# A change to a kernel

A Trainium2 kernel in raw Bass. Each change is traced through the code before it is run; then its result is given, and at the end why.

## The inputs

The reference program's inputs, by name, type and shape:

~~~text
L0_attn_a_hidden_states: float32 [2, 512, 512]
L0_attn_a_q_codes: int32 [512, 4096]
L0_attn_a_q_scales: float32 [4, 4096]
L0_attn_a_k_codes: int32 [512, 1024]
L0_attn_a_k_scales: float32 [4, 1024]
L0_attn_a_v_codes: int32 [512, 1024]
L0_attn_a_v_scales: float32 [4, 1024]
L0_attn_a_o_codes: int32 [4096, 512]
L0_attn_a_o_scales: float32 [32, 512]
L0_attn_b_Wq: float32 [512, 512]
L0_attn_b_Wk: float32 [512, 128]
L0_attn_b_Wv: float32 [512, 128]
L0_attn_b_Wo: float32 [512, 512]
L0_ffn_gate_w: float32 [8, 512]
L0_ffn_lora_A: float32 [8, 64, 512]
L0_ffn_lora_B: float32 [8, 512, 64]
~~~

## The kernel

This version passes the check below. Parts that the changes do not touch are left out, as marked.

~~~python
from contextlib import ExitStack
import numpy as np
import concourse.bass as bass
from concourse import mybir
F32 = mybir.dt.float32
F16 = mybir.dt.float16
BF16 = mybir.dt.bfloat16
I32 = mybir.dt.int32
U32 = mybir.dt.uint32
ALU = mybir.AluOpType
ACT = mybir.ActivationFunctionType
AX = mybir.AxisListType.X
P = 128
B, S, D = 2, 512, 512
TOK = B * S
NT = TOK // P
ST = S // P
KT = D // P
EPS = 1e-5
A_HEADS, KV_HEADS, A_HD = 32, 8, 128
GROUP = A_HEADS // KV_HEADS
B_HEADS, B_HD = 32, 16
B_ST = 4 * B_HD
B_VD = B_HD + 1
# ... lines 25 to 43 left out
FIRST_CODES = ("k", "q0", "q3", "q1", "q2", "v")
FIRST_HIGH = ("k", "q0", "q1", "q3", "q2", "v")
FIRST_POOL = ("k", "q0", "q1", "q2", "v")
PROJ = [("k", 0), ("q", 0), ("q", 1), ("q", 2), ("q", 3), ("v", 0), ("k", 1), ("q", 4), ("q", 5), ("q", 6), ("v", 1),
        ("q", 7)]
PROJ_AT = {name: i for i, name in enumerate(PROJ)}
V_AT = [PROJ_AT["v", b] for b in range(B)]
ROT_AT = [i for i, (n, _) in enumerate(PROJ) if n != "v"]
ROT_OF = {idx: u for u, idx in enumerate(ROT_AT)}
RING_BANKS = (4, 5, 6, 7)
AHEAD = [("k", 0), ("q", 0), ("q", 1)]
RING = [("q", 2), ("cc", 6), ("oo", 3),
        ("q", 3), ("cc", 7), ("v", 0),
        ("k", 1), ("q", 4), ("c", 0), ("oo", 4),
        ("q", 5), ("c", 1), ("oo", 5), ("oo", 6),
        ("q", 6), ("c", 2), ("oo", 7), ("v", 1),
        ("q", 7), ("c", 3), ("n", ("k", 0)),
        ("n", ("q", 0)), ("c", 4), ("o", 0), ("o", 1),
        ("n", ("q", 1)), ("c", 5), ("o", 2)]
# ... lines 63 to 70 stand in the diff
PEAK_BANK = 5
CTX_BANK = 5
SETS = 2 * KV_HEADS
BOTH = 2
SET_STEPS = ((0, 3), (0, 2), (BOTH, 1), (1, 3), (1, 2))
CTX_STEPS = SETS - 3
B_STEPS = [(_q, _c, _i) for _q in range(2) for _c, _i in SET_STEPS]
for _q in range(SETS - 1):
    B_STEPS += [(_q + 2, _c, _i) for _c, _i in SET_STEPS[:4] if _q + 2 < SETS]
    B_STEPS += [(_q - 2, "ctx", 0)] if _q >= 2 else []
    B_STEPS += [(_q + 2, _c, _i) for _c, _i in SET_STEPS[4:] if _q + 2 < SETS]
STEP_AT = {step: i for i, step in enumerate(B_STEPS)}
LAST_OF = {0: (BOTH, 1), 1: (1, 2)}
KEY_BANKS = (4, 6, 7)
EARLY = 5
B_MASK_W, B_MASK = 0, 2 * P
B_CONSTS = 3 * P
MAX_AT = 3 * B_HD
MAX_DN, MAX_W = 2.0 ** -15, -2.0 ** 15
# ... lines 90 to 93 left out
W_COLS = {"lora_a": KT * EXPERTS * RANK, "lora_b": KT * D, "b_q": KT * D, "b_kv": KT * 2 * KV_HEADS * B_HD,
          "b_o": KT * D, "gate": KT * EXPERTS}
# ... lines 96 to 109 left out
def ring_holder(kind, k, place):
    i = ring_place(kind, k) - 4
    while i >= -28:
        held, back = RING[i % 28], i < 0
        before = held[0] in ("cc", "oo")
        if place == "start":
            there = not back and held[0] == "n"
        elif place == "first":
            there = held[0] == "n" if back else not before
        elif place == "last":
            there = back or held[0] != "n"
        elif place == "tail":
# ... lines 122 to 128 left out
def build(nc, t_in, out):
    ctx = ExitStack()
    with ctx:
# ... lines 132 to 135 left out
        banks = ctx.enter_context(nc.psum_tensor("bank", [P, 8, 512], F32))
        bank = [banks[:, i] for i in range(8)]
        x = sb("x", [P, NT, D], F32)
        xt = sb("xt", [P, 2, KT, TOK], F16)
        xt_hi, xt_lo = xt[:, 0], xt[:, 1]
        xn = sb("xn", [P, 2, D], F32)
        rows = sb("rows", [P, 2, 2, D], F16)
# ... lines 143 to 199 left out
        kvcode = sa("kvcode", [P, 2, KT, P], I32)
        kvcode_f = kvcode[:].bitcast(F32)
        kvscale = sa("kvscale", [P, 2, KT, P], F32)
        qcode = sa("qcode", [P, KT, 512], I32)
        qcode_f = qcode[:].bitcast(F32)
        qscale = sa("qscale", [P, KT, 512], F32)
        cos_a = sa("cos_a", [P, S], F32)
        sin_a = sa("sin_a", [P, S], F32)
        wq_hi = sa("wq_hi", [P, KT, 512], F16)
        wq_lo = sa("wq_lo", [P, KT, 512], F16)
        wkv_hi = sa("wkv_hi", [P, 2, KT, P], F16)
        wkv_lo = sa("wkv_lo", [P, 2, KT, P], F16)
# ... lines 212 to 266 left out
        m_turned = rows
# ... lines 268 to 286 left out
        ln_stat, ln_rstd, xn_ready, xt_ps, xthi_done, xt_done = (sem(n) for n in (
            "ln_stat", "ln_rstd", "xn_ready", "xt_ps", "xthi_done", "xt_done"))
# ... lines 289 to 299 left out
        d_turned, d_rows = ([sem(f"{n}{i}") for i in range(2)] for n in ("d_turned", "d_rows"))
        ctx_ps, ctxhi_done, ctx_done, o_ps, o_added = (sem(n) for n in (
            "ctx_ps", "ctxhi_done", "ctx_done", "o_ps", "o_added"))
        g_ps, dif_done, ex_done, gate_step, h_ps, h_done, hs_done, mt_ps, mthi_done, mt_done, y_ps, y_added = (
            sem(n) for n in ("g_ps", "dif_done", "ex_done", "gate_step", "h_ps", "h_done", "hs_done",
                             "mt_ps", "mthi_done", "mt_done", "y_ps", "y_added"))
# ... lines 306 to 315 left out
                             "bctxt", "bctx_ps", "bctx"))
        def load_codes(eng, n, j):
            if n == "kv":
                for i, m in enumerate(n):
                    eng.dma_start(kvcode[:, i], t_in[f"{m}_codes"][bass.ds(j, 1)].rearrange("o p g n -> (o p) g n")
                                  ).then_inc(d_code[n], 16)
            else:
                eng.dma_start({"q": qcode, "o": ocode}[n][:],
                              t_in[f"{n}_codes"][bass.ds(j, 1)].rearrange("o p g n -> (o p) g n")
                              ).then_inc(d_code[n], 16)
        def load_scales(eng, n, j):
            if n == "kv":
                for i, m in enumerate(n):
                    eng.dma_start(kvscale[:, i].rearrange("p g n -> p (g n)"),
                                  t_in[f"{m}_scales"][bass.ds(j * 512, 512)].partition_broadcast(P)).then_inc(d_wscale[n], 16)
            else:
                eng.dma_start({"q": qscale, "o": oscale}[n][:].rearrange("p g n -> p (g n)"),
                              t_in[f"{n}_scales"][bass.ds(j * 2048, 2048)].partition_broadcast(P)).then_inc(d_wscale[n], 16)
        def m_place(ph, t):
# ... lines 335 to 341 stand in the diff
        def _(sp):
            x_in = t_in["x"].rearrange("b s d -> (b s) d").rearrange("(t p) d -> p t d", p=P)
            sp.dma_start(scn, t_in["scales"]).then_inc(d_scale, 16)
            sp.dma_start(ident[:], t_in["ident"]).then_inc(d_ident, 16)
            for t in range(ST):
                sp.dma_start(x[:, t], x_in[:, t]).then_inc(d_x[t], 16)
            load_codes(sp, "q", 0)
            load_scales(sp, "q", 0)
            for dst, src in ((cos_a, "cos_a"), (sin_a, "sin_a"), (mask_f, "mask")):
                sp.dma_start(dst[:], t_in[src]).then_inc(d_const, 16)
            sp.dma_start(x[:, ST:NT, :], x_in[:, ST:NT, :]).then_inc(d_x[ST], 16)
            load_codes(sp, "o", 0)
            load_scales(sp, "o", 0)
            for dst, src in ((cos_b, "cos_b"), (sin_b, "sin_b")):
                sp.dma_start(dst[:], t_in[src]).then_inc(d_table, 16)
            sp.dma_start(sel_f[:], t_in["sel"]).then_inc(d_sel, 16)
            def turn_head(j, s, first):
                sp.wait_ge(plo_done, 32 * j + 4 * s + 4)
                if not (first and s < 2):
                    sp.wait_ge(ctx_ps, 8 * j + s - 1)
                sp.dma_start_transpose(p_turned[:, s % 2], p_row[:, s % 2].rearrange("p c n -> p (c n)")
                                       ).then_inc(d_turned[s % 2], 16)
# ... lines 364 to 373 stand in the diff
                if t >= 3:
                    sp.wait_ge(y_ps, 2 * NT * ph + t - 2)
                elif ph:
                    sp.wait_ge(y_ps, 2 * NT * ph)
# ... lines 378 to 384 stand in the diff
                sp.wait_ge(bq_lo, t + 1)
                sp.dma_start_transpose(qt_b[:, :, t * P:(t + 1) * P], q_stack[:, t % 2]).then_inc(d_q[t % 2], 16)
            def turn_keys(t):
                sp.wait_ge(bk_lo, t + 1)
                sp.dma_start_transpose(kt_b[:, :, t * P:(t + 1) * P], k_stack[:, t % 2]).then_inc(d_k[t % 2], 16)
            def turn_max(q, c):
# ... lines 391 to 396 stand in the diff
                j, b = set_place(q)
                sp.wait_ge(d_mturn[c], 16 * (q + 1))
                for f in range(2):
                    two = slice(f * P // 2 + MAX_AT, f * P // 2 + MAX_AT + 2)
                    sp.dma_start(qt_b[two, 2 * j + c, b * S:(b + 1) * S], m_turned[two, q % 2, c]
                                 ).then_inc(d_mrows[c][q % 2], 16)
            sp.wait_ge(stacks_set, 2)
            for t in range(NT - 2):
                turn_queries(t)
                turn_keys(t)
            turn_max(0, 0)
            place_max(0, 0)
            turn_max(0, 1)
            place_max(0, 1)
            turn_max(1, 0)
            turn_queries(NT - 2)
            place_max(1, 0)
            turn_max(1, 1)
            turn_queries(NT - 1)
            place_max(1, 1)
            turn_max(2, 0)
            turn_max(2, 1)
            place_max(2, 0)
            place_max(2, 1)
            for q in range(3, SETS):
                turn_max(q, 0)
                turn_max(q, 1)
                place_max(q, 0)
                place_max(q, 1)
# ... lines 426 to 432 stand in the diff
            for t in range(NT):
                if t + 3 < NT:
                    turn_hidden(1, t + 3)
                sp.wait_ge(y_added, NT + B * ST + t + 1)
                sp.dma_start(o_out[:, t, :], x[:, t, :]).then_inc(d_out, 16)
            sp.wait_ge(d_out, 16 * NT)
        @block.gpsimd
        def _(pool):
            pool.memset(minus_half[:], -0.5).then_inc(consts, 1)
            pool.memset(one[:], 1.0).then_inc(consts, 1)
            pool.memset(ones_q[:], 1.0).then_inc(consts, 1)
            pool.iota(iota_e[:], pattern=[[1, EXPERTS]], base=0, channel_multiplier=0,
                      allow_small_or_imprecise_dtypes=True).then_inc(consts, 1)
            pool.memset(mask_w[:, 0:S - P], 0.0).then_inc(consts, 1)
            pool.wait_ge(consts, 4)
            def ln_rsqrt(c, t):
                pool.wait_ge(ln_stat, 3 * (NT * c + t) + 3)
                pool.tensor_tensor(rstd[:, t:t + 1], mv[:, t, 1:2], minus_half[:], ALU.pow).then_inc(ln_rstd, 1)
            def dequant(n, code, scale, hi, lo):
# ... lines 452 to 598 left out
            def weighted(ph):
                for t in range(NT):
                    if t % HALF == 0:
                        pool.wait_ge(wfull_done, 2 * ph + t // HALF + 1)
# ... lines 603 to 683 left out
                if t == NT - 2:
                    pool.wait_ge(zeros_done, 5)
                    b_split(0, 0)
                queries_low(t)
            keys_low(NT - 1)
            b_split(1, 0)
            b_split(1, 1)
            for q in range(SETS):
                if q + 2 < SETS:
                    b_split(q + 2, 0)
                b_keep(q, 0, 6)
                b_keep(q, 1, 8)
                if q + 2 < SETS:
                    b_split(q + 2, 1)
                b_keep(q, 2, LOADS)
                b_keep(q, 3, LOADS)
            for t in range(NT):
                ln_rsqrt(3, t)
            weighted(1)
# ... lines 703 to 715 stand in the diff
                act.wait_ge(loaded, count)
                for i, m in enumerate(n):
                    c = QUANT.index(m)
                    src, dst = (code[:, i], code_f[:, i]) if n == "kv" else (code[:], code_f[:])
                    last = act.activation(dst.rearrange("p a b -> p (a b)"), src.rearrange("p a b -> p (a b)"),
                                          ACT.Identity, bias=eight_q[:, c:c + 1], scale=inv_q[:, c:c + 1])
                last.then_inc(done, 1)
            def first_codes(name):
                c = QUANT.index(name[0])
                if name in ("k", "v"):
                    i = 0 if name == "k" else 1
                    src, dst = kvcode[:, i], kvcode_f[:, i]
                    act.wait_ge(d_code["kv"], 32)
                else:
                    h = slice(int(name[1]) * P, (int(name[1]) + 1) * P)
                    src, dst = qcode[:, :, h], qcode_f[:, :, h]
                    act.wait_ge(d_code["q"], 16)
                act.activation(dst, src, ACT.Identity, bias=eight_q[:, c:c + 1], scale=inv_q[:, c:c + 1]
                               ).then_inc(code_first, 1)
# ... lines 735 to 746 left out
            def act_norm(t):
                act.wait_ge(shift_ready, t - ST + 1)
                act.wait_ge(xt_ps, t - 1)
                act.activation(xn[:, t % 2], x[:, t], ACT.Identity, bias=ln_shift[:, t - ST:t - ST + 1],
# ... lines 751 to 757 left out
            ln_hi(0, 0)
            first_high("k")
            first_codes("q0")
            ln_hi(0, 1)
            first_codes("q3")
            ln_hi(0, 2)
            first_codes("q1")
            ln_hi(0, 3)
# ... lines 766 to 790 left out
            def b_exps(q, which):
                home = GROUP * ((q + 1) % 2)
                for i in which:
                    if q == 1 and i == 0:
                        act.wait_ge(bq_lo, NT)
                    if q == 1 and i == 5:
                        act.wait_ge(d_q[0], 16 * HALF)
                        act.wait_ge(d_q[1], 16 * HALF)
# ... lines 799 to 841 left out
            def group(j, first, last):
# ... lines 843 to 848 left out
                if first:
                    ln_hi(0, ST + 2)
# ... lines 851 to 854 left out
                if first:
                    ln_hi(0, ST + 3)
# ... lines 857 to 902 left out
            ln_hi(0, ST)
# ... lines 904 to 907 left out
            ln_hi(0, ST + 1)
# ... lines 909 to 925 left out
            row_hi(1, 0)
            row_hi(1, 1)
            ctx_high(KV_HEADS - 1, "cc", 7)
            row_hi(1, 2)
            w_scale("lora_b")
            row_hi(1, 3)
            w_high("lora_b")
            row_hi(1, ST)
# ... lines 934 to 944 left out
            def gate_exp(ph, h):
                ts = slice(h * HALF, (h + 1) * HALF)
                act.wait_ge(dif_done, 2 * ph + h + 1)
                act.activation(ex[:, ts], dif[:, ts], ACT.Exp, scale=c_gate[:, 0:1]).then_inc(ex_done, 1)
            def h_out(ph, t):
                act.wait_ge(h_ps, NT * ph + t + 1)
                act.activation(hidden[:, t], bank[t % 2][:], ACT.Copy).then_inc(h_done, 1)
            def experts(ph):
                c = 1 + 2 * ph
                for t in range(3):
                    h_out(ph, t)
                    row_hi(c, 5 + t)
                h_out(ph, 3)
                gate_exp(ph, 0)
                h_out(ph, 4)
                h_out(ph, 5)
                rows_high(ph, 0)
                h_out(ph, 6)
                rows_high(ph, 1)
                gate_exp(ph, 1)
                h_out(ph, NT - 1)
# ... lines 966 to 973 stand in the diff
                act.wait_ge(bk_mul, t + 1)
                act.activation(heads_v(bv, t), bank[6 + t % 2][:, P:2 * P].rearrange("p (h d) -> p h d", d=B_HD),
                               ACT.Copy, scale=PROJ_DN_B).then_inc(bv_done, 1)
                act.wait_ge(bq_rot, t + 1)
                if t >= 2:
                    act.wait_ge(d_q[t % 2], 16 * (t // 2))
                st = q_stack[:, i2].rearrange("p (h a e d) -> p h a e d", h=B_HEADS, a=2, e=2)
                rq = rq1[:, i2].rearrange("p (h d) -> p h d", d=B_HD).unsqueeze(2)
                act.activation(st[:, :, 0], rq.broadcast_to([P, B_HEADS, 2, B_HD]), ACT.Copy).then_inc(bq_hi, 1)
                act.wait_ge(bk_rot, t + 1)
                if t >= 2:
                    act.wait_ge(d_k[t % 2], 16 * (t // 2))
# ... lines 986 to 997 stand in the diff
                if 1 <= q <= SETS:
                    b_ctx_out(q - 1)
                if q < SETS:
                    b_exps(q, range(LOADS - 2, LOADS))
            row_hi(3, 0)
            m_high(NT + ST, 1.0)
            m_high(NT + ST + 1, 1.0)
            row_hi(3, 1)
            m_high(NT + ST + 2, 1.0)
            m_high(NT + ST + 3, 1.0)
            row_hi(3, 2)
            row_hi(3, 3)
            row_hi(3, 4)
            experts(1)
        @block.tensor
        def _(pe):
            def three(out_ap, a_hi, a_lo, b_hi, b_lo, k, n, stop=True):
                pe.matmul(out_ap, a_hi, b_hi, start=(k == 0), stop=False)
                pe.matmul(out_ap, a_hi, b_lo, start=False, stop=False)
                return pe.matmul(out_ap, a_lo, b_hi, start=False, stop=(stop and k == n - 1))
            def ln_t(c, t):
                pe.wait_ge(xn_ready, NT * c + t + 1)
# ... lines 1020 to 1026 stand in the diff
                for _ in range(n):
                    pe.matmul(bank[k][:, 0:S - P], mask_w[:, 0:P], mask_w[:, 0:S - P], start=True, stop=True)
            pe.wait_ge(d_ident, 16)
            pe.wait_ge(amaxq_done, 4)
            pe.transpose(bank[2][0:4, 0:P], amax_q[:], ident[:]).then_inc(redq, 1)
            pe.wait_ge(consts, 4)
            pe.wait_ge(top_done, 4)
            pe.matmul(bank[3][:, 0:4], ones_q[:], diag_q[:], start=True, stop=True).then_inc(redq, 1)
            pe.wait_ge(consts, 5)
            keep_busy(4, 12)
            for t in range(ST):
                ln_t(0, t)
                keep_busy(4, 2 if t < ST - 1 else 4)
            pe.wait_ge(xt_done, ST)
            def ring_wait(j, kind, k, place):
                held = ring_holder(kind, k, place)
                if held is None or place == "start" and (kind, k) == ("q", 1):
                    return
                name, i, back = held
                if name in ("c", "cc"):
                    pe.wait_ge(ctx_done, 8 * (j - back - (name == "cc")) + i + 1)
                elif name in ("o", "oo"):
                    pe.wait_ge(o_added, NT * (j - back - (name == "oo")) + i + 1)
                elif name == "n":
# ... lines 1051 to 1053 left out
            def project(j, kind, s, place):
# ... lines 1055 to 1066 left out
                if (kind, s) == ("k", 1) and place == "first":
                    pe.wait_ge(xt_done, NT)
                if kind == "v":
                    for t in range(ST):
                        c0 = (b * ST + t) * P
                        for g in range(KT):
                            mm = three(o_ap[:, t * P:(t + 1) * P], xt_hi[:, g, c0:c0 + P], xt_lo[:, g, c0:c0 + P],
                                       wkv_hi[:, 1, g], wkv_lo[:, 1, g], g, KT)
                else:
                    for g in range(KT):
# ... lines 1077 to 1079 left out
                        mm = three(o_ap[:], a_hi, a_lo, xt_hi[:, g, cols], xt_lo[:, g, cols], g, KT)
                mm.then_inc(proj_ps, 1)
            def scores(j, s, first, zeros_to=None):
# ... lines 1083 to 1089 left out
                for i in A_ORDER:
# ... lines 1091 to 1104 left out
                    mm = pe.matmul(o_ap, q_lo[:, s, qs], k_hi[:, b, 0:w], start=False, stop=True)
                    if i != 0:
                        mm.then_inc(s_ps, 1)
            def a_pv(j, kind, s, ring_j, place):
# ... lines 1109 to 1114 left out
                for kt in range(ST):
# ... lines 1116 to 1123 left out
                    mm = pe.matmul(o_ap, v_lo[:, b, vs], hi, start=False, stop=(kt == ST - 1))
                mm.then_inc(ctx_ps, 1)
            def a_out(j, half, kind, t, ring_j, place):
# ... lines 1127 to 1132 left out
                for hh in range(GROUP):
                    mm = three(bank[ring_bank(kind, t)][:], ctx_hi[:, b * GROUP + hh, ts],
                               ctx_lo[:, b * GROUP + hh, ts], wo_hi[:, half, hh], wo_lo[:, half, hh], hh, GROUP)
                mm.then_inc(o_ps, 1)
            def tail_out(t, heads):
# ... lines 1138 to 1144 left out
                for hh in heads:
                    mm = three(bank[TAIL_BANK[t]][:], ctx_hi[:, b * GROUP + hh, ts], ctx_lo[:, b * GROUP + hh, ts],
                               wo_hi[:, 1, hh], wo_lo[:, 1, hh], hh, GROUP)
                if heads[-1] == GROUP - 1:
                    mm.then_inc(o_ps, 1)
# ... lines 1150 to 1209 left out
            def first_group():
                scores(0, 0, True)
                project(0, "q", 3, "first")
                ln_t(0, ST + 2)
                keep_busy(5, 6)
                pe.wait_ge(xt_done, ST + 2)
                scores(0, 1, True, zeros_to=5)
                ln_t(0, ST + 3)
# ... lines 1218 to 1250 left out
            ln_t(0, ST)
            project(0, "q", 2, "first")
            ln_t(0, ST + 1)
# ... lines 1254 to 1259 left out
            def turn(m, src, ready, count):
# ... lines 1261 to 1264 left out
                for k in range(KT):
                    mm = pe.transpose(bk[:, k * P:(k + 1) * P], src[:, k * P:(k + 1) * P], ident[:])
                mm.then_inc(mt_ps, 1)
            def second(m, name, first=True, last=True):
                wh = w_hi[name][:].rearrange("p (k n) -> p k n", k=KT)
                wl = w_lo[name][:].rearrange("p (k n) -> p k n", k=KT)
# ... lines 1271 to 1280 left out
                for k in range(0 if first else KT // 2, KT if last else KT // 2):
                    ks = slice(k * P, (k + 1) * P)
                    mm = three(bank[y_bank(m)][:], mt[:, place, 0, ks], mt[:, place, 1, ks], wh[:, k], wl[:, k], k, KT)
                if last:
                    mm.then_inc(y_ps, 1)
            def wide(out_ap, t, name, n, ks=range(KT)):
                wh = w_hi[name][:].rearrange("p (k n) -> p k n", k=KT)
                wl = w_lo[name][:].rearrange("p (k n) -> p k n", k=KT)
                ts = slice(t * P, (t + 1) * P)
                for k in ks:
                    mm = three(out_ap, xt_hi[:, k, ts], xt_lo[:, k, ts], wh[:, k], wl[:, k], k, KT)
                return mm
            def experts(ph):
# ... lines 1294 to 1298 left out
                for t in range(NT):
                    if t == NT - 1 and ph == 0:
                        pe.wait_ge(redw[1], 3)
                        pe.transpose(bank[PEAK_BANK][:, P:P + 3], w_peaks[0:3], ident[0:3, 0:3]).then_inc(redw[1], 1)
                    pe.wait_ge(d_rows[t % 2], rows_landed(c, t))
                    if t == 1 and ph == 0:
                        pe.wait_ge(o_added, NT * (KV_HEADS - 1) + 6)
                    if t == NT - 3 and ph == 0:
                        pe.wait_ge(amaxw_done[1], 3)
                        pe.transpose(bank[PEAK_BANK][0:3, 0:P], amax_w[:, 3:6], ident[:]).then_inc(redw[1], 1)
                    if t == HALF:
                        if ph == 0:
                            pe.wait_ge(o_added, NT * KV_HEADS)
                        else:
                            pe.wait_ge(y_added, 2 * NT)
                    e0 = t % HALF * EXPERTS
                    wide(bank[GATE_BANK[ph][t // HALF]][:, e0:e0 + EXPERTS], t, "gate", EXPERTS).then_inc(g_ps, 1)
                    if t >= 2:
                        pe.wait_ge(h_done, f0 + t - 1)
                    wide(bank[t % 2][:], t, "lora_a", D).then_inc(h_ps, 1)
# ... lines 1319 to 1329 stand in the diff
                    w = B_MASK_W + n * P
                    m = B_MASK + n * P // 2
                    for f in range(2):
                        rows = slice(f * P // 2, (f + 1) * P // 2)
                        mm = pe.matmul(out_at[f][:, n * P // 2:(n + 1) * P // 2], sel[rows, w:w + P],
                                       sel[rows, m:m + P // 2], start=False, stop=(n == 1))
                return mm
            def b_scores(q, c, i):
                j, b = set_place(q)
                at = STEP_AT[q, c, i]
                if j == 0 and i == 3 and c == 0:
                    for i2 in range(2):
                        pe.wait_ge(d_q[i2], 16 * ST // 2 * (b + 1))
                        pe.wait_ge(d_k[i2], 16 * ST // 2 * (b + 1))
                if at >= 2:
                    pe.wait_ge(bs_read, at - 1)
                pieces = {1: ((0, 1, 0), (1, 1, 2 * P)), 2: ((c, 2, P), (c, 0, 0)), 3: ((c, 3, 0),)}[i]
                for pair, ti, o in pieces:
                    for f in range(2):
                        rows = slice(f * P // 2, (f + 1) * P // 2)
                        pe.matmul(bank[step_bank(at) + f][:, o:o + (ti + 1) * P],
                                  qt_b[rows, 2 * j + pair, b * S + ti * P:b * S + (ti + 1) * P],
                                  kt_b[rows, j, b * S:b * S + (ti + 1) * P], start=True, stop=False)
                    mm = b_mask([bank[step_bank(at) + f][:, o + ti * P:o + (ti + 1) * P] for f in range(2)])
                mm.then_inc(bs_ps, 1)
            def b_keys(q, step):
                j, b = set_place(q)
                load = LOADS * q + 2 * step
                heads = range(2)
                out_at = [key_bank(load + f) for f in heads]
                if load >= 2:
                    pe.wait_ge(bexp, load - 1)
                if step in (0, 2):
                    pe.wait_ge(d_mrows[step // 2][q % 2], 32 * (q // 2 + 1))
                if load == 0:
                    pe.wait_ge(bs_read, EARLY)
                if step == 4:
                    pieces = ((0, 2, 0), (1, 2, 2 * P))
                else:
                    c = step // 2
                    pieces = ((c, 1, 0), (c, 3, 3 * P)) if step % 2 else ((c, 0, 0),)
                for c, kt, o in pieces:
                    for f in heads:
                        rows = slice(f * P // 2, (f + 1) * P // 2)
                        mm = pe.matmul(out_at[f][:, o:o + S - kt * P], kt_b[rows, j, b * S + kt * P:b * S + (kt + 1) * P],
                                       qt_b[rows, 2 * j + c, b * S + kt * P:(b + 1) * S], start=True, stop=True)
                mm.then_inc(bk_ps, 2)
# ... lines 1377 to 1383 stand in the diff
                if last:
                    mm.then_inc(bq_ps, 1)
            def project_kv(t):
                if t < 2:
                    pe.wait_ge(y_added, NT - 1 + t)
                else:
                    pe.wait_ge(bv_done, t - 1)
# ... lines 1391 to 1397 stand in the diff
            b_scores(0, 0, 3)
            project_q(NT - 2, first=False)
            pe.wait_ge(xt_done, NT * 3)
            b_scores(0, 0, 2)
            project_kv(NT - 2)
            b_scores(0, BOTH, 1)
            project_q(NT - 1, last=False)
            b_scores(0, 1, 3)
            project_q(NT - 1, first=False)
            b_scores(0, 1, 2)
            project_kv(NT - 1)
            b_scores(1, 0, 3)
            pe.wait_ge(bq_mul, NT)
            b_scores(1, 0, 2)
            pe.wait_ge(bs_read, EARLY)
            keep_busy(CTX_BANK, 4)
            b_scores(1, BOTH, 1)
            keep_busy(CTX_BANK, 5)
            pe.wait_ge(bv_done, NT)
# ... lines 1417 to 1422 left out
            def b_pv(quad, kt):
# ... lines 1424 to 1431 left out
                for hh in range(GROUP):
                    rows = slice(hh * P // GROUP, (hh + 1) * P // GROUP)
                    mm = pe.matmul(bank[CTX_BANK][rows, kt * P:S], bv[:, b * ST + kt, j * B_VD:j * B_VD + P // GROUP],
                                   pt[:, GROUP * ((quad + 1) % 2) + hh, T_OFF[kt]:T_OFF[kt] + w], start=(kt == 0),
                                   stop=(kt == ST - 1))
                if kt == ST - 1:
                    mm.then_inc(bctxt_ps, 1)
            def b_ctx_turn(quad):
                pe.wait_ge(bctxt, quad + 1)
                to, turned = bank[ctx_bank(quad)], bctx_ps
                if quad < CTX_STEPS:
                    at = STEP_AT[quad, "ctx", 0]
                    pe.wait_ge(bs_read, at - 1)
                    to, turned = bank[step_bank(at)], bs_ps
                if quad == SETS - 2:
                    pe.wait_ge(bexp, SPARE_LOAD + 1)
                for t in range(ST):
                    mm = pe.transpose(to[:, t * P:(t + 1) * P], hs[:, quad % 2, t * P:(t + 1) * P], ident[:])
                mm.then_inc(turned, 1)
# ... lines 1451 to 1519 left out
        @block.vector
        def _(dve):
            def power_of_two(value, inv, c, red, done, largest, steps):
                dve.wait_ge(red, steps)
                dve.tensor_scalar(value[:, c], largest, 1e-30, None, ALU.max).then_inc(red, 1)
                dve.wait_ge(red, steps + 1)
                dve.tensor_single_scalar(value[:, c].bitcast(U32), value[:, c].bitcast(U32), 0x7F800000,
                                         ALU.bitwise_and).then_inc(red, 1)
                dve.wait_ge(red, steps + 2)
                dve.reciprocal(inv[:, c], value[:, c]).then_inc(red, 1)
                dve.wait_ge(red, steps + 3)
                dve.tensor_scalar(inv[:, c], inv[:, c], W_UP, None, ALU.mult).then_inc(done, 1)
                dve.wait_ge(done, 1)
            def ln_stats(c, t):
                i = 3 * (NT * c + t)
                dve.bn_stats(bn[:, t], x[:, t]).then_inc(ln_stat, 1)
                dve.wait_ge(ln_stat, i + 1)
                dve.bn_aggr(mv[:, t], bn[:, t]).then_inc(ln_stat, 1)
                dve.wait_ge(ln_stat, i + 2)
# ... lines 1539 to 1550 stand in the diff
                dve.wait_ge(xthi_done, NT * c + t + 1)
                dve.scalar_tensor_tensor(out=rows[:, t % 2, 1], in0=bank[XN_BANK[c][t % 2]][:], scalar=X_UP,
                                         in1=rows[:, t % 2, 0], op0=ALU.mult, op1=ALU.subtract).then_inc(xt_done, 1)
# ... lines 1554 to 1560 stand in the diff
                dve.wait_ge(ln_rstd, t + 1)
                dve.tensor_scalar(ln_shift[:, t - ST:t - ST + 1], mv[:, t, 0:1], rstd[:, t:t + 1], -1.0, ALU.mult,
                                  ALU.mult).then_inc(shift_ready, 1)
            off = 0
            dve.wait_ge(d_scale, 16)
            for i, n in enumerate(QUANT):
                w = QUANT_COLS[n]
                dve.tensor_reduce(amax_q[:, i:i + 1], scn[:, off:off + w], AX, ALU.max,
                                  apply_absolute_value=True).then_inc(amaxq_done, 1)
                off += w
            dve.wait_ge(redq, 1)
            dve.tensor_reduce(top_q[:], bank[2][0:4, 0:P], AX, ALU.max).then_inc(top_done, 1)
            dve.wait_ge(top_done, 1)
            dve.tensor_scalar(top_q[:], top_q[:], 1e-30, None, ALU.max).then_inc(top_done, 1)
            dve.wait_ge(top_done, 2)
            dve.tensor_single_scalar(top_q[:].bitcast(U32), top_q[:].bitcast(U32), 0x7F800000, ALU.bitwise_and
                                     ).then_inc(top_done, 1)
            dve.wait_ge(top_done, 3)
            dve.tensor_scalar(diag_q[:], ident[0:4, 0:4], top_q[:, 0:1], None, ALU.mult).then_inc(top_done, 1)
# ... lines 1580 to 1591 left out
            for t in range(2, ST):
                dve.wait_ge(d_x[t], 16)
                ln_stats(0, t)
                ln_norm(0, t - 2)
            for t in range(2, ST):
                ln_lo(0, t - 2)
                ln_norm(0, t)
            for t in range(2, ST):
                ln_lo(0, t)
# ... lines 1601 to 1692 left out
            def group(j, first, last):
                a_max(j, 0)
                if first:
                    ln_stats(0, ST + 3)
                    ln_lo(0, ST)
                    ln_lo(0, ST + 1)
# ... lines 1699 to 1701 left out
                if first:
                    ln_factor(ST + 3)
                    ln_lo(0, ST + 2)
# ... lines 1705 to 1707 left out
                if first:
                    ln_lo(0, ST + 3)
# ... lines 1710 to 1792 left out
            ln_norm(1, 0)
            ln_norm(1, 1)
            row_lo(1, 0)
            row_lo(1, 1)
            ctx_low(KV_HEADS - 1, "cc", 7)
            o_add(KV_HEADS - 1, "oo", 3, True)
            ln_norm(1, 2)
            row_lo(1, 2)
            o_add(KV_HEADS - 1, "oo", 4, True)
            ln_norm(1, 3)
            o_add(KV_HEADS - 1, "oo", 5, True)
            row_lo(1, 3)
            o_add(KV_HEADS - 1, "oo", 6, True)
            ln_norm(1, 4)
            o_add(KV_HEADS - 1, "oo", 7, True)
            row_lo(1, 4)
            ln_norm(1, 5)
            ln_norm(1, 6)
            w_largest("b_o")
            row_lo(1, 5)
            w_largest("b_kv")
            row_lo(1, 6)
            ln_norm(1, 7)
            row_lo(1, 7)
# ... lines 1817 to 1825 left out
            pair = [P, HALF, TOP_K]
            all_e = [P, HALF, TOP_K, EXPERTS]
            def gate_choice(ph, h):
                ts = slice(h * HALF, (h + 1) * HALF)
                tiles = range(h * HALF, (h + 1) * HALF)
                dve.wait_ge(g_ps, NT * ph + (h + 1) * HALF)
                step(dve.tensor_copy(lg[:, ts], bank[GATE_BANK[ph][h]][:, 0:HALF * EXPERTS].rearrange(
                    "p (t e) -> p t e", t=HALF)))
# ... lines 1834 to 1844 left out
            def gate_weights(ph, h):
                ts = slice(h * HALF, (h + 1) * HALF)
# ... lines 1847 to 1865 left out
                                         op0=ALU.mult, op1=ALU.add).then_inc(y_added, 1)
            def y_stats(m, t, factor, after):
                y_add(m, t, factor)
                dve.wait_ge(y_added, m + 1)
                ln_stats(after, t)
            def experts(ph):
                m0 = ph * 2 * NT
                gate_choice(ph, 0)
                gate_weights(ph, 0)
                if ph == 0:
                    w_factors(1)
                rows_low(ph, 0)
                rows_low(ph, 1)
                gate_choice(ph, 1)
                gate_weights(ph, 1)
                rows_low(ph, 2)
                for t in range(NT):
                    if t + 3 < NT:
                        rows_low(ph, t + 3)
# ... lines 1885 to 1897 stand in the diff
            def rope_products(src, o1, o2, t):
                heads = src.shape[1] // B_HD
                cs = cos_b[:, t % ST].unsqueeze(1)
                s4 = src.rearrange("p (h a d) -> p h a d", a=2, d=H2)
                v2 = o2.rearrange("p (h a d) -> p h a d", a=2, d=H2)
                for a in range(2):
                    sn = sin_b[:, t % ST, a].unsqueeze(1)
                    dve.tensor_tensor(v2[:, :, a], s4[:, :, 1 - a], sn.broadcast_to([P, heads, H2]), ALU.mult)
                return dve.tensor_tensor(o1.rearrange("p (h d) -> p h d", d=H2),
                                         src.rearrange("p (h d) -> p h d", d=H2),
                                         cs.broadcast_to([P, 2 * heads, H2]), ALU.mult)
            def b_ctx(quad):
                j, b = set_place(quad)
                step = quad < CTX_STEPS
                k = ctx_bank(quad)
                if step:
                    at = STEP_AT[quad, "ctx", 0]
                    k = step_bank(at)
                    dve.wait_ge(bs_ps, at + 1)
# ... lines 1917 to 1925 left out
            def b_max(q, c, i):
# ... lines 1927 to 1932 left out
                    dve.tensor_reduce(smax_b[:, q % 2, c, :, 2], two[:, :, P:4 * P], AX, ALU.max)
                    last = dve.tensor_reduce(smax_b[:, q % 2, c, :, 0], two[:, :, 0:P], AX, ALU.max)
                elif i == 1:
                    last = dve.tensor_reduce(smax_b[:, q % 2, :, :, 1].rearrange("p c f -> p f c"),
                                             two.rearrange("p f (c n) -> p f c n", c=2), AX, ALU.max)
                else:
                    last = dve.tensor_reduce(smax_b[:, q % 2, c, :, i], two, AX, ALU.max)
                last.then_inc(bs_read, 1)
            def rope_q(t):
                dve.wait_ge(bq_ps, t + 1)
                if t >= 2:
                    dve.wait_ge(bq_lo, t - 1)
                rope_products(bank[t % 2][:], rq1[:, t % 2], rq2[:, t % 2], t).then_inc(bq_mul, 1)
            def rope_k(t):
                dve.wait_ge(bkv_ps, t + 1)
                if t >= 2:
                    dve.wait_ge(bk_lo, t - 1)
                rope_products(bank[6 + t % 2][:, 0:P], rk1[:, t % 2], rk2[:, t % 2], t).then_inc(bk_mul, 1)
            dve.wait_ge(d_table, 32)
# ... lines 1952 to 1958 stand in the diff
            rope_q(NT - 2)
            b_max(0, 0, 2)
            rope_k(NT - 2)
            b_max(0, BOTH, 1)
            b_max(0, 1, 3)
            rope_q(NT - 1)
            b_max(0, 1, 2)
            rope_k(NT - 1)
            for c, i in SET_STEPS:
                b_max(1, c, i)
            def m_both(m):
                dve.wait_ge(mt_ps, m - NT + 1)
                dve.tensor_copy(mt_hi[:, m % 2], bank[MT_BANK[m % 2]][:]).then_inc(mthi_done, 1)
                m_low(m, 1.0)
            def out_add(t):
                y_add(NT + t, t, c_out_b)
                dve.wait_ge(y_added, NT + t + 1)
                ln_stats(3, t)
            for q in range(SETS + 2):
# ... lines 1978 to 1992 left out
                if q == SETS:
                    dve.wait_ge(bexp, LOADS * SETS)
                    ln_norm(3, 0)
                    m_both(NT + 3)
                    row_lo(3, 0)
# ... lines 1998 to 2001 left out
            ln_norm(3, 1)
            out_add(4)
            m_low(NT + ST + 2, 1.0)
            row_lo(3, 1)
# ... lines 2006 to 2009 left out
            ln_norm(3, 2)
            out_add(6)
            row_lo(3, 2)
            out_add(7)
            ln_norm(3, 3)
            ln_norm(3, 4)
            for t in range(3, NT):
                row_lo(3, t)
                if t + 2 < NT:
                    ln_norm(3, t + 2)
# ... lines 2020 to 2050 left out
def kernel(**inputs):
# ... lines 2052 to 2055 left out
    tiles = lambda w: w.reshape(KT, P, -1).transpose(1, 0, 2).reshape(P, -1)
    def even_odd(w, heads):
        return w.reshape(-1, heads, A_HD // 2, 2).swapaxes(2, 3).reshape(w.shape)
    def by_group(w):
        return w.reshape(KT, P, KV_HEADS, -1).transpose(2, 1, 0, 3)
    def scales_by_group(w):
        return w.reshape(KT, KV_HEADS, -1).transpose(1, 0, 2).reshape(-1)
# ... lines 2063 to 2088 left out
~~~

## The check

Each version is built for the chip and then run in the instruction-level simulator with its race detector on. The run must end, and the outputs must be finite and agree with the reference within bounds. A version can fail by a data race, a semaphore race, a deadlock, NaN or inf, wrong values, a read of memory that it has not written, or a refusal by the build. The simulator fills memory that was never written with NaN and refuses most reads of bytes that still belong to an earlier tile.

## Change 1, to the kernel above

~~~diff
--- before.py
+++ after.py
@@ -63,8 +63,8 @@
 assert len(RING) == 28
 TAIL_BANK = {3: 6, 4: 5, 5: 1, 6: 6, 7: 4}
 T_OFF = {0: 0, 1: S, 3: S + 3 * P, 2: 2 * S}
-LN_BANK = {0: (0, 1, 0, 1, 6, 1, 6, 6), 2: (2, 3, 2, 3, 2, 3, 2, 3)}
-XN_BANK = {1: (3, 2), 3: (4, 3)}
+LN_BANK = (0, 1, 0, 1, 6, 1, 6, 6)
+XN_BANK = {1: (3, 2), 2: (2, 3), 3: (4, 3)}
 HALF = NT // 2
 GATE_BANK = [(7, 4), (5, 2)]
 MT_BANK = [2, 0]
@@ -335,7 +335,11 @@
             n = NT * ph + t
             return n % 3, 16 * (n // 3 + 1)
         def rows_landed(c, t):
-            return 16 * (HALF * (c // 2) + t // 2 + 1)
+            return 16 * (HALF * (c - 1) + t // 2 + 1)
+        def turn_rows(eng, c, t):
+            eng.wait_ge(xt_done, NT * c + t + 1)
+            eng.dma_start_transpose(xt[:, :, :, t * P:(t + 1) * P].rearrange("p i k n -> p (i k) n"),
+                                    rows[:, t % 2].rearrange("p i n -> p (i n)")).then_inc(d_rows[t % 2], 16)
         block = ctx.enter_context(nc.Block())
         N_CONST = 3
         @block.sync
@@ -364,10 +368,6 @@
             for j in range(KV_HEADS):
                 for s in range(8):
                     turn_head(j, s, j == 0)
-            def turn_rows(c, t):
-                sp.wait_ge(xt_done, NT * c + t + 1)
-                sp.dma_start_transpose(xt[:, :, :, t * P:(t + 1) * P].rearrange("p i k n -> p (i k) n"),
-                                       rows[:, t % 2].rearrange("p i n -> p (i n)")).then_inc(d_rows[t % 2], 16)
             def turn_hidden(ph, t):
                 place, _ = m_place(ph, t)
                 sp.wait_ge(mt_done, 2 * NT * ph + t + 1)
@@ -378,7 +378,7 @@
                 sp.dma_start_transpose(mt[:, place].rearrange("p i (k n) -> p (i k) n", n=P),
                                        m_rows[:, t % 2].rearrange("p i n -> p (i n)")).then_inc(d_m[place], 16)
             for t in range(NT):
-                turn_rows(1, t)
+                turn_rows(sp, 1, t)
             for t in range(NT):
                 turn_hidden(0, t)
             def turn_queries(t):
@@ -391,6 +391,8 @@
                 sp.wait_ge(bsplit_done, 2 * q + c + 1)
                 if q >= 2:
                     sp.wait_ge(d_mrows[c][q % 2], 32 * (q // 2))
+                elif c == 0:
+                    sp.wait_ge(d_rows[q], rows_landed(2, NT - 2 + q))
                 sp.dma_start_transpose(m_turned[:, q % 2, c].rearrange("p (i n) -> p i n", n=P),
                                        m_stack[:, q % 2, c].rearrange("p i n -> p (i n)")).then_inc(d_mturn[c], 16)
             def place_max(q, c):
@@ -426,7 +428,7 @@
                 if q < 5:
                     turn_keys(NT - 5 + q)
             for t in range(NT):
-                turn_rows(3, t)
+                turn_rows(sp, 3, t)
             o_out = out.rearrange("b s d -> (b s) d").rearrange("(t p) d -> p t d", p=P)
             for t in range(3):
                 turn_hidden(1, t)
@@ -703,13 +705,13 @@
         @block.scalar
         def _(act):
             def ln_hi(c, t):
-                act.wait_ge(xt_ps, NT * (c // 2) + t + 1)
+                act.wait_ge(xt_ps, t + 1)
                 act.activation(xt_hi[:, :, t * P:(t + 1) * P],
-                               bank[LN_BANK[c][t]][:].rearrange("p (k n) -> p k n", k=KT),
+                               bank[LN_BANK[t]][:].rearrange("p (k n) -> p k n", k=KT),
                                ACT.Copy, scale=X_UP).then_inc(xthi_done, 1)
             def row_hi(c, t):
                 act.wait_ge(xn_ready, NT * c + t + 1)
-                if c == 3 or t >= 2:
+                if c > 1 or t >= 2:
                     act.wait_ge(d_rows[t % 2], rows_landed(c, t) - 16)
                 act.activation(rows[:, t % 2, 0], bank[XN_BANK[c][t % 2]][:], ACT.Copy, scale=X_UP).then_inc(xthi_done, 1)
             def codes(j, n, code, code_f, loaded, count, done):
@@ -966,8 +968,12 @@
                 for t in range(2, NT):
                     rows_high(ph, t)
                     if ph == 0:
+                        if t == NT - 1:
+                            row_hi(2, 0)
                         w, n = beside[t - 2]
                         w(n)
+                if ph == 0:
+                    row_hi(2, 1)
             experts(0)
             def stack_high(t):
                 i2 = t % 2
@@ -986,12 +992,14 @@
                 st = k_stack[:, i2].rearrange("p (h e a d) -> p h e a d", h=KV_HEADS, e=4, a=2)
                 rk = rk1[:, i2].rearrange("p (h d) -> p h d", d=B_HD).unsqueeze(2)
                 act.activation(st[:, :, :, 0], rk.broadcast_to([P, KV_HEADS, 4, B_HD]), ACT.Copy).then_inc(bk_hi, 1)
-            ln_hi(2, 0)
-            ln_hi(2, 1)
+            turn_rows(act, 2, 0)
+            turn_rows(act, 2, 1)
             for t in range(NT):
                 if t + 2 < NT:
-                    ln_hi(2, t + 2)
+                    row_hi(2, t + 2)
                 stack_high(t)
+                if t + 2 < NT:
+                    turn_rows(act, 2, t + 2)
             for q in range(SETS + 2):
                 if q < SETS:
                     b_exps(q, range(LOADS - 2))
@@ -1020,7 +1028,7 @@
                 if t >= 2:
                     pe.wait_ge(xt_done, NT * c + t - (c > 0 or t != NT - 1))
                 for k in range(KT):
-                    mm = pe.transpose(bank[LN_BANK[c][t]][:, k * P:(k + 1) * P],
+                    mm = pe.transpose(bank[LN_BANK[t]][:, k * P:(k + 1) * P],
                                       xn[:, t % 2, k * P:(k + 1) * P], ident[:])
                 mm.then_inc(xt_ps, 1)
             def keep_busy(k, n):
@@ -1319,11 +1327,7 @@
                 if ph == 0:
                     pe.wait_ge(wlo_done, 9)
                 for t in range(NT):
-                    if ph == 0 and t == NT - 1:
-                        ln_t(2, 0)
                     second(m0 + t, "lora_b")
-                if ph == 0:
-                    ln_t(2, 1)
             experts(0)
             def b_mask(out_at):
                 for n in range(2):
@@ -1377,7 +1381,7 @@
             pe.wait_ge(wlo_done, 9 + 4 + 2)
             def project_q(t, first=True, last=True):
                 if first:
-                    pe.wait_ge(xt_done, 2 * NT + t + 1)
+                    pe.wait_ge(d_rows[t % 2], rows_landed(2, t))
                     if t >= 2:
                         pe.wait_ge(bq_mul, t - 1)
                 mm = wide(bank[t % 2][:], t, "b_q", D, range(0 if first else KT // 2, KT if last else KT // 2))
@@ -1391,7 +1395,6 @@
                 wide(bank[6 + t % 2][:, 0:2 * P], t, "b_kv", 2 * P).then_inc(bkv_ps, 1)
             for t in range(NT - 2):
                 project_q(t)
-                ln_t(2, t + 2)
                 project_kv(t)
             pe.wait_ge(zeros_done, 5)
             project_q(NT - 2, last=False)
@@ -1539,12 +1542,12 @@
                 dve.tensor_scalar(mv[:, t, 1:2], mv[:, t, 1:2], EPS, None, ALU.add).then_inc(ln_stat, 1)
             def ln_norm(c, t):
                 i = NT * c + t
-                if c % 2:
+                if c:
                     dve.wait_ge(xt_done, i - 1)
                 elif t >= 2:
-                    dve.wait_ge(xt_ps, NT * (c // 2) + t - 1)
+                    dve.wait_ge(xt_ps, t - 1)
                 dve.wait_ge(ln_rstd, i + 1)
-                to = bank[XN_BANK[c][t % 2]][:] if c % 2 else xn[:, t % 2]
+                to = bank[XN_BANK[c][t % 2]][:] if c else xn[:, t % 2]
                 dve.tensor_scalar(to, x[:, t], mv[:, t, 0:1], rstd[:, t:t + 1], ALU.subtract,
                                   ALU.mult).then_inc(xn_ready, 1)
             def row_lo(c, t):
@@ -1554,7 +1557,7 @@
             def ln_lo(c, t):
                 dve.wait_ge(xthi_done, NT * c + t + 1)
                 dve.scalar_tensor_tensor(out=xt_lo[:, :, t * P:(t + 1) * P],
-                                         in0=bank[LN_BANK[c][t]][:].rearrange("p (k n) -> p k n", k=KT),
+                                         in0=bank[LN_BANK[t]][:].rearrange("p (k n) -> p k n", k=KT),
                                          scalar=X_UP, in1=xt_hi[:, :, t * P:(t + 1) * P], op0=ALU.mult,
                                          op1=ALU.subtract).then_inc(xt_done, 1)
             def ln_factor(t):
@@ -1885,13 +1888,14 @@
                     if ph:
                         y_add(m0 + t, t, c_ffn)
                         continue
+                    if t == NT - 2:
+                        row_lo(2, 0)
+                        ln_norm(2, 1)
                     if t == NT - 1:
-                        ln_norm(2, 1)
-                        ln_lo(2, 0)
                         ln_norm(2, 2)
-                        ln_lo(2, 1)
+                        row_lo(2, 1)
                     y_stats(m0 + t, t, c_ffn, 2)
-                    if t == NT - 3:
+                    if t == NT - 4:
                         ln_norm(2, 0)
             experts(0)
             H2 = B_HD // 2
@@ -1952,7 +1956,7 @@
             for t in range(NT - 2):
                 rope_q(t)
                 rope_k(t)
-                ln_lo(2, t + 2)
+                row_lo(2, t + 2)
                 if t + 3 < NT:
                     ln_norm(2, t + 3)
             b_max(0, 0, 3)
~~~

### Trace

1. Hunks in order.
- `LN_BANK` shrinks to one tuple; `XN_BANK` gains 2: banks (2, 3).
- `rows_landed` becomes 16*(4*(c-1) + t//2 + 1). `turn_rows` moves out and takes an engine; `d_rows` and `xt` are touched.
- SP: the call gains `sp`; `turn_max` gains a `d_rows[q]` wait for q<2, c=0; the phase-3 call gains `sp`.
- ACT: `ln_hi` loses its phase term; the `row_hi` guard is `c > 1`; `row_hi(2, 0)` and `row_hi(2, 1)` enter `experts(0)`; `turn_rows(act, 2, t)` and `row_hi(2, t+2)` replace `ln_hi(2, ...)`.
- PE: all `ln_t(2, ...)` go; `project_q` waits on `d_rows`.
- DVE: `ln_norm` for c=2 writes PSUM; `row_lo(2, ...)` replaces `ln_lo`; phase-2 steps of `experts(0)` move.

2. Constants. `rows_landed(1, t)` is 16, 16, 32, 32, ..., 64, as before. Phase 2 gives 80 to 128. Phase 3 gives 144 to 192, where the old formula gave 80 to 128. Each `d_rows[i]` gets four increments of 16 a phase, so 64 per phase agrees with the formula.

3. Can SP and ACT increments of `d_rows` meet one wait? `row_hi(2, 0)` waits for `d_rows[0]` at 80-16=64, all of phase 1. `row_lo(2, 0)` waits for `xthi_done` 17, and `turn_rows(act, 2, 0)` waits for `xt_done` 17. So the first ACT transfer on that semaphore is issued after the last SP transfer landed. Middle trip: `row_hi(2, 4)` waits for 96, after which transfer 4 takes it to 112. Last trip: `row_hi(2, 6)` waits for 112, then 128. `row_hi(3, 0)` waits for 144-16=128 before SP's next one. The parity-1 counts match. Only one transfer per semaphore is in flight, which closes it.

4. Is `rows` reused too early? `row_hi(2, t)` overwrites `rows[:, t % 2, 0]` after transfer t-2 landed by that wait. `row_lo` writes half 1 after `xthi_done` 16+t+1, which follows the same wait. The transfer waits for `xt_done`, so both halves are written. Closed.

5. `m_turned = rows`: does `turn_max(0, 0)` overwrite rows that ACT's transfer 6 still reads? `sp.wait_ge(d_rows[q], rows_landed(2, NT - 2 + q))` gives `d_rows[0]` at 128 for q=0 and `d_rows[1]` at 128 for q=1. `turn_max(q, 1)` comes later on SP, after that wait. For q>=2 the slot was already taken over. Closed by the added line.

6. `xt` contents. `turn_rows(act, 2, t)` overwrites columns that `wide(..., "lora_a", ...)` read in phase 1. `h_out(0, 7)` waits for `h_ps` 8 on ACT before any of these DMAs; `h_ps` follows the gate read in the in-order matmul stream. Closed. Readers: `project_q(t)` waits for `rows_landed(2, t)` on the right parity (80 for t=0 and 1, 96 for t=2, 128 for t=6 and 7), and `project_kv(t)` follows on PE. `xt[:, :, :, ...]` is laid out as in phase 1. Closed.

7. Banks 2 and 3. `ln_norm(2, t)` writes fp32, legal for DVE. Within phase 2, `ln_norm(2, 2)` waits for `xt_done` 17, that is `row_lo(2, 0)`, which followed ACT's read of bank 2. `ln_norm(2, 3)` waits for 18. ACT on one bank and DVE on the other do not collide.

8. Are those banks free at the new, earlier place after `y_stats(4)`? `h_out` uses 0 and 1, `GATE_BANK[0]` 7 and 4, `PEAK_BANK` 5. Phase 1 used 3 and 2 through `row_lo(1, 7)`, earlier on DVE. `y_bank` is left out; the `project_kv` waits `NT - 1 + t` on banks 6 and 7 fit m=6 and m=7 there. No printed user of 2 or 3 remains, but the m=5 bank is not shown.

9. At the far end, PE waits for `xt_done` `NT * 3` before `b_scores(0, 0, 2)`. That is now `row_lo(2, 7)`, the last access to bank 3, so the wait keeps its meaning. The first `b_scores` has a hidden `step_bank`; before it, `project_q(6)` requires transfer 6, after `row_lo(2, 6)`, much as before.

10. Deadlock in `experts(0)`. DVE finishes `rows_low(0, 7)` at t=4, then `y_stats(4)` and `ln_norm(2, 0)`. ACT passes `rows_high(0, 7)`, then `row_hi(2, 0)` waits for `xn_ready` 17. DVE at t=6 does `row_lo(2, 0)`, then `ln_norm(2, 1)`, `xn_ready` 18. At t=7 it does `ln_norm(2, 2)`, then `row_lo(2, 1)`, which needs `row_hi(2, 1)`, itself needing only 18 and `d_rows[1]` at 64. No cycle on these lines. `ln_norm(2, 0)` also needs `ln_rstd` 17 from Pool; Pool's order and the last `beside` step, now behind `row_hi(2, 0)`, are left out.

11. Deadlock in the projection loop, trip 0. ACT `row_hi(2, 2)` needs `xn_ready` 19 and `d_rows[0]` 80; both are already issued. `stack_high(0)` needs projection 0, which needs only 80. DVE does `rope_q(0)`, `rope_k(0)`, then `row_lo(2, 2)`, `xt_done` 19, and ACT issues transfer 2. PE `project_q(2)` needs 96 from it. Trip 4: transfer 6 is issued after `stack_high(4)`, which needs projection 4 and no later projection. Trip 5: `row_hi(2, 7)` needs `ln_norm(2, 7)` from DVE trip 4. SP reaches its new 128 waits after `turn_queries(5)` and `turn_keys(5)`; ACT's transfer 7 comes after `stack_high(5)`. That needs `d_q[1]` at 32, from `turn_queries(3)`. No cycle.

12. Removed waits. PE's `ln_t(2, ...)` also ordered it behind DVE. Bank 0 for `project_q(0)` was last read by `h_out(0, 6)`. That precedes `row_hi(2, 0)` on in-order ACT, and `d_rows[0]` 80 follows it. `xt_ps` now counts phase 0 alone, and `ln_hi` waits for t+1. Closed.

13. Two transposing queues. ACT's `turn_rows(2, 3)` and SP's `turn_queries(0)` have no wait between them; SP's last `turn_hidden` may also overlap. The Trainium skill warns that DMA transposes from SP and ACT in flight together silently corrupt both destinations on the chip. Their bytes and semaphores differ, so this is not a same-memory conflict. Whether the simulator reproduces the corruption is not stated. This is a real hardware hazard that stays open.

14. Weighing. The counts, buffers and banks close on the printed lines. The riskiest new access is `m_turned` over `rows`, closed by the `d_rows[q]` wait. Open risks are the crossbar overlap, hidden `y_bank`, and Pool's order. The forecast is a pass in the simulator, with the overlap a hazard on the chip.

Verdict before the run: it passes the check (chance of passing: 66 in 100).

### Result

The version failed with a data race.

~~~text
RaceCondition: Serialization hazard (transpose DMA then transpose DMA): the earlier instruction completes at semaphore $206 >= 48 and engine Activation has only waited for $206 >= 32 when the current instruction issues; two descriptor streams (different issuing engines or SWDGE queues) may have crossbar transposes in flight at the same time. On trn2 both complete with status ok while whole source rows can land in the wrong columns of both destinations. Make that engine wait for the value the earlier instruction completes at, its full completion count: a smaller count, or waiting only until the earlier instruction has issued, is not enough.
Earlier instruction:
I-292 :  SP DmaTransposeAnt wait:S[y_ps]>=4 out=[dt.float16@mt_set:[[3072, 128], [128, 8], [1, 128]]] in=[dt.float16@m_stack_set:[[2048, 128], [1, 1024]]] tile_src_rows=16 tile_src_cols=128  update:S[d_m0]+=16
Current instruction:
I-2491 : ACT DmaTransposeAnt wait:S[xt_done]>=17 out=[dt.float16@xt_set:[[8192, 128], [1024, 8], [1, 128]]] in=[dt.float16@rows_set:[[2048, 128], [1, 1024]]] tile_src_rows=16 tile_src_cols=128  update:S[d_rows0]+=16
~~~

## Trying a fix

Step 13 found this fault: I-292 is one of SP's `turn_hidden` transposes (`d_m0`, full count 48), and I-2491 is `turn_rows(act, 2, 0)`, with only 32 awaited. `turn_queries` and `turn_keys` interleave likewise, so issuing all phase-2 transposes from SP cures every pair.

~~~diff
--- before.py
+++ after.py
@@ -403,6 +403,9 @@
                     sp.dma_start(qt_b[two, 2 * j + c, b * S:(b + 1) * S], m_turned[two, q % 2, c]
                                  ).then_inc(d_mrows[c][q % 2], 16)
+            turn_rows(sp, 2, 0)
+            turn_rows(sp, 2, 1)
             sp.wait_ge(stacks_set, 2)
             for t in range(NT - 2):
+                turn_rows(sp, 2, t + 2)
                 turn_queries(t)
                 turn_keys(t)
@@ -993,12 +996,8 @@
                 rk = rk1[:, i2].rearrange("p (h d) -> p h d", d=B_HD).unsqueeze(2)
                 act.activation(st[:, :, :, 0], rk.broadcast_to([P, KV_HEADS, 4, B_HD]), ACT.Copy).then_inc(bk_hi, 1)
-            turn_rows(act, 2, 0)
-            turn_rows(act, 2, 1)
             for t in range(NT):
                 if t + 2 < NT:
                     row_hi(2, t + 2)
                 stack_high(t)
-                if t + 2 < NT:
-                    turn_rows(act, 2, t + 2)
             for q in range(SETS + 2):
                 if q < SETS:
~~~

All printed transposes now issue from SP, one stream. The `d_rows` counts and the `xt_done` waits stay. The new risk is a deadlock on in-order SP: `turn_rows(sp, 2, t + 2)` needs `rope_k(t)` and `stack_high(t - 1)`, which on the printed lines need only transposes up to `turn_queries(t - 3)` and `turn_keys(t - 3)`, plus row transfer t, all issued earlier. Left-out Pool order and `y_bank` could still hide a second fault. Chance of passing: 80 in 100.

The patched version passed the check.

The run bears out the repair: with every printed DMA transpose issued from `sp`, the check passes and no second transposing stream is left to overlap, so the hazard is cured, though the patched version was not run on a chip. It gives up ACT as issuer: each phase-2 row transfer now takes its turn on SP, ahead of `turn_queries(t)`. No printed line calls for another mend; the left-out Pool order and `y_bank` were not examined singly.

## Why change 1 failed

The rule stands in the Trainium skill's DMA page: the later stream's first transpose must wait for the earlier stream's full completion count, and separate buffers do not help. Before the change, phase 2 transposed through `ln_t(2, ...)` on PE, and the printed DMA transposes all came from `sp`, one stream that needed no such wait. By the same page the output on a trn2 chip can be corrupted.

The trace in hindsight. Step 13 reached the hazard: "SP's last `turn_hidden` may also overlap". It then kept it only as a hardware hazard: "Their bytes and semaphores differ, so this is not a same-memory conflict." That left open whether the check reports more than shared bytes, and step 14 still forecast a pass while calling the overlap "a hazard on the chip".

The printed lines point further than "may", though the waits inside `y_add`, `second`, `rows_high` and the `beside` calls are left out; the message settles it, with 32 of 48 awaited. `row_lo(2, 0)`, which brings `xt_done` to 17, and `ln_norm(2, 1)`, for which ACT waits in `row_hi(2, 1)`, both stand before DVE's `y_stats` of tile 6, so DVE has not yet waited there for that tile's product, which comes after the transfer of `turn_hidden(0, 6)`. Step 13 did not follow these lines; the transfer reported, which waits for `y_ps` 4, is that of tile 6, one before the last. Its other pair, transfer 3 against `turn_queries(0)`, also has no printed wait; the run stopped before showing it, and in the patched version both sides are on SP.

The counts of steps 2, 3 and 5 hold on recount.

To carry over. When a change issues DMA transposes from a second queue, look at each pair of transposes on the two queues that may be in flight together, whichever queue comes first. The later one must wait for the earlier one's full completion count, even where the buffers are disjoint, or both must issue from one queue.
